# A change to a kernel

A Trainium2 kernel in raw Bass. Each change is traced through the code before it is run; then its result is given, and at the end why.

## The inputs

From the reference program:

~~~python
kernel_name = 'mk_macaron_d1_jaxref_r4_ead143'
_drawn_inputs = setup_inputs
def setup_inputs(seed: int=0):
    np.random.seed(seed)
    _w = jnp.asarray
    def _L0_attn_setup():
        import jax, jax.numpy as jnp
        import numpy as np
        B, T, D, H = (1, 1024, 256, 16)
        HD = D // H
        W_LOCAL = 64
        N_GLOBAL = 64
        key = jax.random.key(seed)
        ks = jax.random.split(key, 7)
        s = 0.02
        return {'hidden_states': jax.random.normal(ks[0], (B, T, D), dtype=jnp.float32), 'Wqkv': jax.random.normal(ks[1], (D, 3 * D), dtype=jnp.float32) * s, 'bqkv': jnp.zeros((3 * D,), dtype=jnp.float32), 'Wout': jax.random.normal(ks[2], (D, D), dtype=jnp.float32) * s, 'bout': jnp.zeros((D,), dtype=jnp.float32), 'Wg': jax.random.normal(ks[3], (D, 1), dtype=jnp.float32) * s, 'bg': jnp.zeros((1,), dtype=jnp.float32)}
    _L0_attn_in = _L0_attn_setup()
    def _L0_ffn_setup():
        import jax, jax.numpy as jnp
        import numpy as np
        import math
        EMBED_DIM = 256
        FFN_DIM = 1024
        N_EXPERTS = 8
        TOP_K = 2
        CAP_FACTOR = 1.25
        key = jax.random.key(seed)
        k0, k1, k2, k3 = jax.random.split(key, 4)
        B, S = (4, 512)
        x = jax.random.normal(k0, (B, S, EMBED_DIM), dtype=jnp.float32)
        Wr = jax.random.normal(k1, (EMBED_DIM, N_EXPERTS), dtype=jnp.float32) * 0.02
        W1 = jax.random.normal(k2, (N_EXPERTS, EMBED_DIM, FFN_DIM), dtype=jnp.float32) * 0.02
        W2 = jax.random.normal(k3, (N_EXPERTS, FFN_DIM, EMBED_DIM), dtype=jnp.float32) * 0.02
        return {'x': x, 'Wr': Wr, 'W1': W1, 'W2': W2}
    _L0_ffn_in = _L0_ffn_setup()
    _d = {'L0_attn_hidden_states': _L0_attn_in['hidden_states'], 'L0_attn_Wqkv': _L0_attn_in['Wqkv'], 'L0_attn_bqkv': _L0_attn_in['bqkv'], 'L0_attn_Wout': _L0_attn_in['Wout'], 'L0_attn_bout': _L0_attn_in['bout'], 'L0_attn_Wg': _L0_attn_in['Wg'], 'L0_attn_bg': _L0_attn_in['bg'], 'L0_ffn_Wr': _L0_ffn_in['Wr'], 'L0_ffn_W1': _L0_ffn_in['W1'], 'L0_ffn_W2': _L0_ffn_in['W2']}
    _x0 = _d['L0_attn_hidden_states']
    _d['L0_attn_hidden_states'] = jax.random.normal(jax.random.fold_in(jax.random.key(seed), 1), (4, 2048, 256), dtype=_x0.dtype)
    del _x0
    return _d
def setup_inputs(seed=0):
    import zlib
    import numpy as np
    out = dict(_drawn_inputs(seed))
    spreads = {'L0_attn_bqkv': (0.0, 0.1), 'L0_attn_bout': (0.0, 0.1)}
    factors = {'L0_attn_Wqkv': 6.934, 'L0_attn_Wg': 8.0}
    for name, (base, spread) in spreads.items():
        noise = np.random.default_rng([zlib.crc32(name.encode()), seed]).standard_normal(out[name].shape)
        drawn = base * np.exp(spread * noise) if base else spread * noise
        out[name] = jnp.asarray(drawn.astype(out[name].dtype))
    for name, factor in factors.items():
        out[name] = (out[name] * factor).astype(out[name].dtype)
    return out
~~~

## The kernel

This version passes the check below. Parts that the changes do not touch are left out, as marked.

~~~python
import concourse.bass as bass
from concourse import mybir
from contextlib import ExitStack
FP32, FP16, BF16, I32 = mybir.dt.float32, mybir.dt.float16, mybir.dt.bfloat16, mybir.dt.int32
ALU = mybir.AluOpType
ACT = mybir.ActivationFunctionType
AX = mybir.AxisListType
P = 128
BATCH, SEQ, D = 4, 2048, 256
TOK = BATCH * SEQ
HEADS, HD = 16, 16
PAIRS = HEADS // 2
WINDOW = 64
N_GLOBAL = 64
EXPERTS, FFN, TOP_K = 8, 1024, 2
CAP = -(-TOK * TOP_K * 5 // (4 * EXPERTS))
EPS = 1e-5
KD = D // P
KF = FFN // P
GROUP = 4
GTOK = GROUP * P
GROUPS = TOK // GTOK
SLOTS = 256
HALVES = SLOTS // P
TILES = (TOK * TOP_K + EXPERTS * (SLOTS - 1)) // SLOTS
FULL_TILES = TOK * TOP_K // SLOTS
LIST_PAD = EXPERTS * TOK
SEQP = SEQ + 2 * WINDOW
QT = 64
SPAN = 4 * QT
# ... lines 31 to 34 left out
VW = 2 * (HD + 1)
VROW = PAIRS * 2 * VW
WORDS = 4
# ... lines 38 to 43 left out
class Memory:
    semaphores = []
    def __init__(self, nc, ctx, phase):
        self.nc, self.ctx, self.phase = nc, ctx, phase
    def sb(self, name, shape, dt=FP32):
        return self.ctx.enter_context(self.nc.sbuf_tensor(f"{self.phase}_{name}", shape, dt))
    def ps(self, name, shape=(P, 512), dt=FP32):
        return self.ctx.enter_context(self.nc.psum_tensor(f"{self.phase}_{name}", list(shape), dt))
    def sem(self, name):
        s = self.ctx.enter_context(self.nc.semaphore(f"{self.phase}_{name}"))
        self.semaphores.append(s)
        return s
    def lasting_sem(self, name):
        return self.ctx.enter_context(self.nc.semaphore(name))
class Chain:
    def __init__(self, eng, sem, base=0):
        self.eng, self.sem, self.base, self.n = eng, sem, base, 0
    def __call__(self, ins):
        self.n += 1
        ins.then_inc(self.sem, 1)
        self.eng.wait_ge(self.sem, self.base + self.n)
def clear_semaphores(nc):
    with nc.Block() as block:
        @block.gpsimd
        def _(pool):
            for s in Memory.semaphores:
                pool.sem_clear(s)
    Memory.semaphores.clear()
def constants(m):
# ... lines 73 to 76 left out
    c["first"] = m.sb("first", [P, EXPERTS])
    c["base"] = m.sb("base", [P, EXPERTS])
    c["token"] = m.sb("token", [P, GROUP])
    c["power"] = m.sb("power", [P, GROUP])
    c["count"] = m.sb("count", [P, EXPERTS])
    c["start_of"] = m.sb("start_of", [1, TILES], I32)
# ... lines 83 to 88 stand in the diff
            c[name] = [[m.lasting_sem(f"{name}_{b}{h}") for h in range(HALVES)] for b in range(2)]
    c["w1"] = m.sb("w1", [P, EXPERTS, 2, KD * FFN], FP16)
    c["w2"] = m.sb("w2", [P, EXPERTS, 2, KF * D], FP16)
# ... lines 92 to 106 left out
def set_constants(pool, c, const_set):
    link = Chain(pool, const_set)
    link(pool.memset(c["ident"][:, :], 0.0))
    link(pool.affine_select(out=c["ident"][:, :], in_=c["ident"][:, :], compare_op=ALU.not_equal, fill=1.0,
                            base=0, pattern=[[-1, P]], channel_multiplier=1))
    link(pool.memset(c["power"][:, :], -0.5))
    link(pool.iota(c["first"][:, :], pattern=[[-1, EXPERTS]], base=EXPERTS, channel_multiplier=0,
                   allow_small_or_imprecise_dtypes=True))
    link(pool.iota(c["base"][:, :], pattern=[[TOK, EXPERTS]], base=0, channel_multiplier=0,
                   allow_small_or_imprecise_dtypes=True))
    link(pool.memset(c["ident16"][:, :], 0.0))
    link(pool.affine_select(out=c["ident16"][:, :], in_=c["ident16"][:, :], compare_op=ALU.not_equal, fill=1.0,
                            base=0, pattern=[[-1, P]], channel_multiplier=1))
    return link
def set_mask(link, pool, c):
    link(pool.memset(c["mask"][:, :, :], 0.0))
    for half in (0, QT):
        rows = slice(half, half + QT)
        left, right = c["mask"][rows, 0, :], c["mask"][rows, 1, :]
        link(pool.affine_select(out=left, in_=left, compare_op=ALU.is_ge, fill=MASKED,
# ... lines 127 to 136 stand in the diff
    xnT = [m.sb(f"xnT{b}", [P, KD, GTOK]) for b in two]
    wr = m.sb("wr", [P, KD, EXPERTS])
    before = m.sb("before", [P, P], BF16)
# ... lines 140 to 155 left out
    slot = m.sb("slot", [P, 2, GROUP])
# ... lines 157 to 159 left out
    psT = [m.ps(f"psT{k}") for k in range(KD)]
# ... lines 161 to 173 left out
    counts_i = m.sb("counts_i", [1, EXPERTS], I32)
    tiles_of = m.sb("tiles_of", [1, EXPERTS])
    last = m.sb("last", [1, EXPERTS])
# ... lines 177 to 190 left out
        zero32 = zeros[:, 0:2 * D].bitcast(FP32)
        fill_set, list_filled, filled, copied = (
            m.sem("fill_set"), m.sem("list_filled"), m.sem("filled"), m.sem("copied"))
# ... lines 194 to 202 left out
        one_row = m.sb("one_row", [1, P], FP16)
# ... lines 204 to 214 left out
    def exists(g):
        return 0 <= g < GROUPS
    with nc.Block() as block:
        @block.sync
        def _(sp):
# ... lines 220 to 246 left out
            def copy_x(g):
                rows = slice(g * GTOK, (g + 1) * GTOK)
                sp.dma_start(acc_d[rows, :].rearrange("(p j) d -> p (j d)", p=P),
                             x_src[rows, :].rearrange("(p j) d -> p (j d)", p=P)).then_inc(copied, 16)
            def fill_lists(name, done):
# ... lines 252 to 254 left out
                sp.dma_start(scratch[name][LIST_PAD:LIST_PAD + SLOTS, :].rearrange("(p s) e -> p s e", p=1),
                             empty[0:1, :, :]).then_inc(done, 16)
# ... lines 257 to 266 stand in the diff
                for side in (0, SEQP - WINDOW):
                    for r in range(2 * D // P):
                        sp.dma_start(ks[r, :, :, side:side + WINDOW], zk).then_inc(filled, 16)
                        n += 1
                    sp.dma_start(vs[side:side + WINDOW, :, :],
                                 zeros[0:WINDOW, :].rearrange("p (b n) -> p b n", b=BATCH)).then_inc(filled, 16)
                    sp.dma_start(scratch["padk"][0:1, side:side + WINDOW], padk[0:1, 0:WINDOW]).then_inc(filled, 16)
                    n += 2
                sp.dma_start(scratch["padk"][0:1, WINDOW:WINDOW + SEQ].rearrange("a (p s) -> (a p) s", p=16),
                             zeros[0:16, 0:SEQ // 16]).then_inc(filled, 16)
# ... lines 277 to 502 left out
        def _(dve):
# ... lines 504 to 566 left out
                    link(dve.tensor_tensor(key[:, :, :], key[:, :, :], over(c["first"]), ALU.mult))
# ... lines 568 to 600 left out
                    dve.tensor_scalar(entry[b][:, k, :, 0], c["token"][:, :], float(g * GTOK), None, ALU.add)
# ... lines 602 to 604 left out
            def step(g):
# ... lines 606 to 621 left out
                if g == -2:
# ... lines 623 to 625 left out
                    dve.tensor_copy(run[:, :], c["base"][:, :]).then_inc(counted, 1)
# ... lines 627 to 629 left out
            link(dve.tensor_tensor(c["count"][:, :], run[:, :], c["base"][:, :], ALU.subtract))
            count = c["count"][0:1, :]
            link(dve.tensor_reduce(most[:, :], count, AX.X, ALU.max))
            link(dve.tensor_scalar(c["over_cap"][:, :], most[:, :], float(cap), None, ALU.is_gt))
            link(dve.tensor_scalar(counts_i[:, :], count, float(SLOTS - 1), None, ALU.add))
# ... lines 635 to 640 stand in the diff
            for e in range(EXPERTS - 1):
                link(dve.tensor_scalar(past[:, :], tile[:, :], last[:, e:e + 1], None, ALU.is_ge))
                link(dve.tensor_tensor(expert[:, :], expert[:, :], past[:, :], ALU.add))
# ... lines 644 to 655 left out
def capacity_phase(nc, ctx, c, scratch, which, cap=CAP):
    m = Memory(nc, ctx, f"cap{which}")
    over_cap, iotas = c["over_cap"], m.sem("iotas")
    S = TOK * EXPERTS // P
# ... lines 660 to 664 left out
    one_row = m.sb("one_row", [P, S])
    same = m.sb("same", [P, P])
    earlier = m.sb("earlier", [P, P])
    bit = m.sb("bit", [P, 1], I32)
    one_i = m.sb("one_i", [P, 1], I32)
# ... lines 670 to 675 left out
    entries_in, entries_out = m.sem("entries_in"), m.sem("entries_out")
    rows_ready, sums_ready = m.sem("rows_ready"), m.sem("sums_ready")
    search, gates_done = m.sem("search"), m.sem("gates_done")
    pool_links = 8
    lists = scratch[f"list{which}"][0:LIST_PAD, :].rearrange("(p s) e -> p s e", p=P)
# ... lines 681 to 700 stand in the diff
            with dve.If(flag > 0):
                s = Chain(dve, search)
                dve.wait_ge(iotas, pool_links)
                dve.wait_ge(entries_in, 16)
                s(dve.tensor_copy(gates[:, :], entries[:, :, 1].bitcast(FP32)))
                s(dve.memset(floor_i[:, :], 0))
                s(dve.memset(bit[:, :], 1 << (SEARCH_BITS - 1)))
                with dve.Fori(0, SEARCH_BITS) as i:
                    t = Chain(dve, search, 3 + i * SEARCH_LINKS)
                    t(dve.tensor_tensor(guess[:, :], floor_i[:, :], bit[:, :], ALU.bitwise_or))
                    dve.tensor_scalar(above[:, :], gates[:, :], guess[:, :].bitcast(FP32), None, ALU.is_ge, ALU.add,
                                      accum_out=in_row[:, 0:1]).then_inc(rows_ready, 1)
                    dve.wait_ge(sums_ready, i + 1)
                    t(dve.tensor_scalar(enough[:, :], ps[:, 0:1], float(cap), -1.0, ALU.is_ge, ALU.mult))
                    t(dve.tensor_tensor(enough[:, :], enough[:, :], bit[:, :], ALU.bitwise_and))
                    t(dve.tensor_tensor(floor_i[:, :], floor_i[:, :], enough[:, :], ALU.bitwise_or))
                    t(dve.tensor_tensor(bit[:, :], bit[:, :], one_i[:, :], ALU.logical_shift_right))
                    assert t.n == SEARCH_LINKS
                s = Chain(dve, search, 3 + SEARCH_BITS * SEARCH_LINKS)
                level = floor_i[:, :].bitcast(FP32)
                s(dve.tensor_scalar(above[:, :], gates[:, :], level, None, ALU.is_gt, ALU.add,
                                    accum_out=in_row[:, 0:1]))
                s(dve.tensor_scalar(equal[:, :], gates[:, :], level, None, ALU.is_equal, ALU.add,
                                    accum_out=in_row[:, 1:2]))
                dve.sem_inc(rows_ready, 1)
                dve.wait_ge(sums_ready, SEARCH_BITS + 1)
                s(dve.tensor_scalar(room[:, :], ps[:, 0:1], -1.0, float(cap), ALU.mult, ALU.add))
                s(dve.tensor_tensor(room[:, :], room[:, :], ps[:, 1:2], ALU.subtract))
                s(dve.tensor_tensor_scan(rank[:, :], one_row[:, :], equal[:, :], 0.0, ALU.mult, ALU.add))
                s(dve.scalar_tensor_tensor(equal[:, :], rank[:, :], room[:, :], equal[:, :], ALU.is_le, ALU.mult))
                s(dve.tensor_tensor(above[:, :], above[:, :], equal[:, :], ALU.add))
                s(dve.tensor_tensor(entries[:, :, 1].bitcast(FP32), gates[:, :], above[:, :], ALU.mult))
                dve.sem_inc(gates_done, 1)
        @block.tensor
        def _(pe):
            flag = pe.value_load(over_cap[0:1, 0:1], min_val=0, max_val=1)
            with pe.If(flag > 0):
                with pe.Fori(0, SEARCH_BITS) as i:
                    pe.wait_ge(rows_ready, i + 1)
                    pe.matmul(ps[:, 0:1], same[:, :], in_row[:, 0:1], start=True, stop=True).then_inc(sums_ready, 1)
                pe.wait_ge(rows_ready, SEARCH_BITS + 1)
                pe.matmul(ps[:, 0:1], same[:, :], in_row[:, 0:1], start=True, stop=True)
                pe.matmul(ps[:, 1:2], earlier[:, :], in_row[:, 1:2], start=True, stop=True).then_inc(sums_ready, 1)
        @block.sync
        def _(sp):
            flag = sp.value_load(over_cap[0:1, 0:1], min_val=0, max_val=1)
            with sp.If(flag > 0):
                sp.dma_start(entries[:, :, :], lists).then_inc(entries_in, 16)
# ... lines 749 to 757 stand in the diff
    source = [m.sb(f"source{b}", [P, HALVES], I32) for b in two]
    entry = [m.sb(f"entry{b}", [P, HALVES, WORDS], I32) for b in two]
    x = [m.sb(f"x{b}", [P, HALVES, D]) for b in two]
# ... lines 761 to 763 left out
    psT = m.ps("psT")
    psH = [m.ps(f"psH{f}") for f in range(PAIRS_F)]
    psY = [m.ps(f"psY{b}") for b in two]
    def both(name):
        return [m.sem(f"{name}{b}") for b in two]
# ... lines 769 to 771 left out
    x_in, added = c[f"x_in{which}"], c[f"added{which}"]
# ... lines 773 to 778 stand in the diff
                body(2 * i + b, i, b)
# ... lines 780 to 787 left out
    with nc.Block() as block:
        @block.sync
        def _(sp):
            def load_entries(dst, n, done):
                start = sp.value_load(c["start_of"][0:1, bass.ds(n, 1)], min_val=0, max_val=LIST_PAD)
                sp.dma_start(dst[:, :, :],
                             list_d[bass.ds(start, SLOTS), :].rearrange("(h p) e -> p h e", p=P)).then_inc(done, 16)
            def tile(n, i, b):
                if follows(n, 2):
                    sp.wait_ge(normal[b], i + 1)
                    load_entries(wanted[b], n + 2, wanted_in[b])
                for h in two:
                    sp.wait_ge(added[b][h], 16 * i)
# ... lines 801 to 806 stand in the diff
            def gather(i, b):
# ... lines 808 to 830 left out
            def landed(n):
                for t in (n - 1, n):
                    for h in two:
                        pool.wait_ge(added[t % 2][h], 16 * (t // 2 + 1))
# ... lines 835 to 840 stand in the diff
        @block.tensor
        def _(pe):
# ... lines 843 to 851 left out
            def tile(n, i, b):
# ... lines 853 to 873 left out
                for h in two:
                    for f in range(KF):
# ... lines 876 to 878 left out
                        for wh, hh in terms:
                            ins = pe.matmul(psY[b][:, h * D:(h + 1) * D], hT[b][hh][:, f, h * P:(h + 1) * P],
                                            w2[:, wh, f * D:(f + 1) * D],
# ... lines 882 to 888 stand in the diff
            def normalise(i, b, h):
# ... lines 890 to 923 left out
        def _(dve):
            def sources(i, b):
                dve.wait_ge(wanted_in[b], 16 * i + 16)
                for h in two:
                    dve.wait_ge(x_in[b][h], 16 * i)
                dve.tensor_scalar(source[b][:, :], wanted[b][:, :, 0], TOK - 1, None,
                                  ALU.bitwise_and).then_inc(source_ready[b], 1)
            def tokens_lo(i, b):
                dve.wait_ge(xT_hi[b], i + 1)
                dve.tensor_tensor(xT[b][1][:, :, :].rearrange("p k n -> p (k n)"), psT[:, :],
                                  xT[b][0][:, :, :].rearrange("p k n -> p (k n)"),
                                  ALU.subtract).then_inc(xT_lo[b], 1)
            def tile(n, i, b):
                for f2 in range(PAIRS_F):
                    dve.wait_ge(h_hi[f2], n + 1)
                    dve.scalar_tensor_tensor(
                        hT[b][1][:, 2 * f2:2 * f2 + 2, :].rearrange("p f n -> p (f n)"), psH[f2][:, :], 0.0,
                        hT[b][0][:, 2 * f2:2 * f2 + 2, :].rearrange("p f n -> p (f n)"),
                        ALU.max, ALU.subtract).then_inc(h_lo[f2], 1)
                if follows(n, 1):
# ... lines 944 to 952 stand in the diff
    two = range(2)
    NG = 3 * D + 1
    W_COLUMNS = ((0, D, W_ATT), (D, 2 * D, W_ATT * SCORE_SCALE), (2 * D, NG, W_ATT))
# ... lines 956 to 968 left out
    qk = [m.sb(f"qk{b}", [P, 4, 2, GTOK], FP16) for b in two]
# ... lines 970 to 973 left out
    psT = [m.ps(f"psT{k}") for k in range(KD)]
# ... lines 975 to 985 left out
    qk_out, v_out, gate_out = both("qk_out"), both("v_out"), both("gate_out")
    v_sum, v_ready, v_hi, v_rows = both("v_sum"), both("v_ready"), both("v_hi"), both("v_rows")
    exp_ready, gate_ready = both("exp_ready"), both("gate_ready")
    turns = GROUPS // 2
# ... lines 990 to 992 left out
    with nc.Block() as block:
        @block.sync
        def _(sp):
# ... lines 996 to 1000 left out
            sp.dma_start(bias_v[:, :], weights["bqkv"][2 * D:3 * D].partition_broadcast(P)).then_inc(w_in, 16)
            sp.dma_start(bias_g[:, :], weights["bg"].partition_broadcast(P)).then_inc(w_in, 16)
            def load(i, s):
                i, b = group_turn(i, s)
                sp.wait_ge(xn_ready[b], i)
                sp.dma_start(x[b][:, :, :], group(scratch["acc1"], 2 * i + b)).then_inc(x_in[b], 16)
            def store(i, s):
                i, b = group_turn(i, s)
# ... lines 1009 to 1023 stand in the diff
                sp.wait_ge(gate_ready[b], i + 1)
                sp.dma_start(group(scratch["gate"], 2 * i + b), gate[b][:, :, :]).then_inc(gate_out[b], 16)
            def step(i, s):
                if group_exists(i, s + 3):
                    load(i, s + 3)
                if group_exists(i, s):
# ... lines 1030 to 1036 stand in the diff
        def _(pool):
            for b in two:
# ... lines 1039 to 1076 left out
        def _(act):
# ... lines 1078 to 1089 left out
            def high(i, s):
                i, b = group_turn(i, s)
                act.wait_ge(turned[b], i + 1)
                for k in range(KD):
                    ins = act.activation(xT[b][0][:, k, :], psT[k][:, :], ACT.Copy)
# ... lines 1095 to 1101 stand in the diff
                                   bias=bias_qk[:, n:n + 1]).then_inc(qk_hi[n % 2], 1)
            def gates(i, s):
# ... lines 1104 to 1241 left out
def attention_phase(nc, ctx, c, scratch):
    m = Memory(nc, ctx, "att")
    two, four = range(2), range(4)
    TILES_S = SPAN // QT
    DUOS_S = TILES_S * PAIRS // 2
    BODY = 2 * DUOS_S
    TURNS = SPANS // 2
# ... lines 1249 to 1254 stand in the diff
    v1 = [m.sb(f"v1{b}", [P, TILES_S, VROW], FP16) for b in two]
    vg = [m.sb(f"vg{b}", [P, VROW], FP16) for b in two]
# ... lines 1257 to 1262 left out
    prob32 = [m.sb(f"prob32{b}", [P, 4 * P]) for b in two]
    probT = [[m.sb(f"probT{b}{h}", [P, 4, P], FP16) for h in two] for b in four]
    share = [m.sb(f"share{b}", [P, 4, 2]) for b in two]
# ... lines 1266 to 1268 left out
    psT = [m.ps(f"psT{b}", [P, 4, P]) for b in two]
    psO = [m.ps(f"psO{b}", [P, 512]) for b in two]
    GLOBAL = 2 * LOCAL
    def both(name):
        return [m.sem(f"{name}{b}") for b in two]
    def each(name):
        return [m.sem(f"{name}{b}") for b in four]
    pad_ready, q_cleared, k_cleared, v_cleared = (
        m.sem("pad_ready"), m.sem("q_cleared"), m.sem("k_cleared"), m.sem("v_cleared"))
    q_in, k_in, gate_in, v_in, stored = both("q_in"), both("k_in"), both("gate_in"), both("v_in"), both("stored")
    scored, exped, used = each("scored"), each("exped"), each("used")
    peaked, lowered, exped_g = both("peaked"), both("lowered"), both("exped_g")
# ... lines 1281 to 1287 stand in the diff
        return s >= 0 and (not isinstance(i, int) or i * BODY + s < TURNS * BODY)
    def use(i, s, buffers):
# ... lines 1290 to 1295 stand in the diff
        batch = i // (SEQ // SPAN // 2)
        tok = 2 * SPAN * i + SPAN * b
# ... lines 1298 to 1307 left out
    with nc.Block() as block:
        @block.gpsimd
        def _(pool):
            link = Chain(pool, pad_ready)
            link(pool.memset(pad_rows[:, :], 0.0))
            link(pool.affine_select(out=pad_rows[:, :], in_=pad_rows[:, :], compare_op=ALU.not_equal, fill=PAD_Q,
                                    base=-PARTS * HD, pattern=[[-QT, 2]], channel_multiplier=1))
# ... lines 1315 to 1332 stand in the diff
                if s % DUOS_S == 1:
                    pool.wait_ge(stored[sb], 32 * i)
                pool.wait_ge(taken[half], use(i, s, 4) + 1)
                sums = parts[half][:, :, :, :].rearrange("p (w u) g n -> p u w g n", u=2)
                pool.tensor_tensor(out[sb][:, t, :, half, :, :], sums[:, :, :, 0, :], sums[:, :, :, 1, :],
# ... lines 1338 to 1344 stand in the diff
        @block.sync
        def _(sp):
            sp.wait_ge(k_cleared, 2)
            qs = scratch["qs"].rearrange("(r a n) t -> a n r t", a=2, n=2 * HD)
            ks = scratch["ks"].rearrange("(r a n) t -> a n r t", a=2, n=2 * HD)
            vs = scratch["vs"]
            def load_keys(i, b):
# ... lines 1352 to 1359 stand in the diff
                                     ks[a][of, :, bass.ds(global_keys, N_GLOBAL)]).then_inc(k_in[b], 16)
                        n += 2
                    r0 = QT * a + PARTS * HD
                    sp.dma_start(k[b][r0:r0 + 1, :, 0:SPAN_K],
                                 scratch["padk"][0:1, bass.ds(at, SPAN_K)].unsqueeze(1).to_broadcast(
                                     [1, PAIRS, SPAN_K])).then_inc(k_in[b], 16)
                    n += 1
                assert n == K_LOADS, n
            def load_queries(i, b):
# ... lines 1369 to 1376 stand in the diff
                tok, first, _, global_keys = places(i, b)
                for t in two:
# ... lines 1379 to 1382 left out
                for u in two:
                    rows, cols = slice(QT * u, QT * u + QT), slice(u * VROW // 2, (u + 1) * VROW // 2)
# ... lines 1385 to 1428 left out
        def _(pe):
# ... lines 1430 to 1448 left out
            def turn(i, s):
                i, s = duo(i, s)
# ... lines 1451 to 1460 stand in the diff
                             c["ident"][:, :]).then_inc(turned[b], 1)
            def values(i, s):
                i, s = duo(i, s)
                sb, t, r = where(s)
                b, bank = s % 2, s // 2 % 2
                if s % DUOS_S == 0:
# ... lines 1467 to 1473 stand in the diff
                fixed = vg[sb][:, :].rearrange("p (r h n) -> p r h n", r=PAIRS, h=2)
                terms = ((0, 0), (0, 1), (1, 0))
# ... lines 1476 to 1497 left out
        @block.scalar
# ... lines 1499 to 1514 stand in the diff
                act.wait_ge(lowered[s // 2 % 2], use(i, s, 4) + 1)
                if reused(i, s):
                    act.wait_ge(turned[s % 2], use(i, s, 2) - 1)
# ... lines 1518 to 1543 left out
        def _(dve):
# ... lines 1545 to 1560 left out
            def lower_global(i, s):
# ... lines 1562 to 1564 left out
                if reused(i, s):
                    dve.wait_ge(turned[0], use(i, s, 2) - 1)
                dve.tensor_tensor(probG[b][:, :, :, :], scores_global(s),
                                  peak[b][:, :, :].unsqueeze(3).to_broadcast([P, 2, 2, N_GLOBAL]),
# ... lines 1569 to 1594 stand in the diff
                _, _, b, n, sums = bank_of(i, s)
                dve.wait_ge(shared[b], n + 1)
                dve.wait_ge(added[b], n)
                for a in two:
                    rows, cols = slice(QT * a, QT * a + QT), slice((HD + 1) * a, (HD + 1) * a + HD)
# ... lines 1600 to 1602 left out
            def step(i, s):
# ... lines 1604 to 1609 left out
                if exists(i, s + 8):
# ... lines 1611 to 1641 stand in the diff
    dram("padk", [1, SEQP], FP16)
    dram("gate", [TOK, 2])
    dram("att", [TOK, D])
    dram("x2", [TOK, D])
    weights = dict(wqkv=wqkv, bqkv=bqkv, wout=wout, bout=bout, wg=wg, bg=bg, wr=wr, w1=w1, w2=w2)
    with ExitStack() as ctx:
        c = constants(Memory(nc, ctx, "const"))
# ... lines 1649 to 1665 stand in the diff
    import numpy as np
# ... lines 1667 to 1670 left out
    for name in _INS:
        a = np.ascontiguousarray(inputs[name])
        arrays[f"in_{name}"] = a
        args.append(nc.dram_tensor(f"in_{name}", a.shape, mybir.dt.from_np(a.dtype), kind="ExternalInput").ap())
# ... lines 1675 to 1678 left out
~~~

## The check

Each version is built for the chip and then run in the instruction-level simulator with its race detector on. The run must end, and the outputs must be finite and agree with the reference within bounds. A version can fail by a data race, a semaphore race, a deadlock, NaN or inf, wrong values, a read of memory that it has not written, or a refusal by the build. The simulator fills memory that was never written with NaN and refuses most reads of bytes that still belong to an earlier tile.

## Change 1, to the kernel above

~~~diff
--- before.py
+++ after.py
@@ -83,6 +83,7 @@
     c["expert_of"] = m.sb("expert_of", [1, TILES], I32)
     c["over_cap"] = m.sb("over_cap", [1, 1], I32)
     c["in_use"] = m.sb("in_use", [1, TILES], I32)
+    c["tail_of"] = m.sb("tail_of", [1, EXPERTS], I32)
     c["list_out"] = [m.lasting_sem(f"list_out{b}") for b in range(2)]
     for w in (1, 2):
         for name in (f"x_in{w}", f"added{w}"):
@@ -127,10 +128,10 @@
                                 base=0, pattern=[[1, QT]], channel_multiplier=-1))
         link(pool.affine_select(out=right, in_=right, compare_op=ALU.is_ge, fill=MASKED,
                                 base=0, pattern=[[-1, QT]], channel_multiplier=1))
-def router_phase(nc, ctx, c, scratch, which, x_src, weights, cap=CAP):
+def router_phase(nc, ctx, c, scratch, which, x_src, acc_d, weights, cap=CAP):
     m = Memory(nc, ctx, f"route{which}")
     first_time = which == 1
-    acc_d, list_d = scratch[f"acc{which}"], scratch[f"list{which}"]
+    list_d = scratch[f"list{which}"]
     two = range(2)
     x = [m.sb(f"x{b}", [P, GROUP, D]) for b in range(X_BUFS)]
     xn = [m.sb(f"xn{b}", [P, GROUP, D]) for b in range(XN_BUFS)]
@@ -257,10 +258,9 @@
                 return LIST_FILLS
             def fill():
                 n = fill_lists("list2", filled)
-                for name in ("acc1", "acc2"):
-                    for h in range(HALVES):
-                        sp.dma_start(scratch[name][TOK + h * P:TOK + (h + 1) * P, :], zero32).then_inc(filled, 16)
-                        n += 1
+                for h in range(HALVES):
+                    sp.dma_start(scratch["acc1"][TOK + h * P:TOK + (h + 1) * P, :], zero32).then_inc(filled, 16)
+                    n += 1
                 ks = scratch["ks"].rearrange("(r p) (b t) -> r p b t", p=P, b=BATCH)
                 zk = zeros[:, 0:BATCH * WINDOW].rearrange("p (b t) -> p b t", b=BATCH)
                 vs = scratch["vs"].rearrange("(b t) n -> t b n", b=BATCH)
@@ -635,6 +635,11 @@
             link(dve.tensor_scalar(counts_i[:, :], counts_i[:, :], SLOTS.bit_length() - 1, None,
                                    ALU.arith_shift_right))
             link(dve.tensor_copy(tiles_of[:, :], counts_i[:, :]))
+            link(dve.tensor_copy(counts_i[:, :], count))
+            link(dve.tensor_scalar(counts_i[:, :], counts_i[:, :], SLOTS.bit_length() - 1, None,
+                                   ALU.arith_shift_right))
+            link(dve.scalar_tensor_tensor(c["tail_of"][:, :], counts_i[:, :], float(SLOTS), c["base"][0:1, :],
+                                          ALU.mult, ALU.add))
             link(dve.tensor_tensor_scan(last[:, :], ones[:, :], tiles_of[:, :], 0.0, ALU.mult, ALU.add))
             link(dve.memset(expert[:, :], 0.0))
             link(dve.memset(begin[:, :], 0.0))
@@ -681,20 +686,22 @@
     with nc.Block() as block:
         @block.gpsimd
         def _(pool):
-            link = Chain(pool, iotas)
-            for t, least in ((same, 0), (earlier, 1)):
-                v = t[:, :].rearrange("p (e r) -> p e r", r=P // EXPERTS)
-                link(pool.memset(t[:, :], 1.0))
-                link(pool.affine_select(out=v, in_=v, compare_op=ALU.is_ge, fill=0.0, base=0,
-                                        pattern=[[-(P // EXPERTS), EXPERTS], [0, P // EXPERTS]],
-                                        channel_multiplier=1))
-                end = P // EXPERTS - 1 if least == 0 else -1
-                link(pool.affine_select(out=v, in_=v, compare_op=ALU.is_ge, fill=0.0, base=end,
-                                        pattern=[[P // EXPERTS, EXPERTS], [least, P // EXPERTS]],
-                                        channel_multiplier=-1))
-            link(pool.memset(one_row[:, :], 1.0))
-            link(pool.memset(one_i[:, :], 1))
-            assert link.n == pool_links, link.n
+            flag = pool.value_load(over_cap[0:1, 0:1], min_val=0, max_val=1)
+            with pool.If(flag > 0):
+                link = Chain(pool, iotas)
+                for t, least in ((same, 0), (earlier, 1)):
+                    v = t[:, :].rearrange("p (e r) -> p e r", r=P // EXPERTS)
+                    link(pool.memset(t[:, :], 1.0))
+                    link(pool.affine_select(out=v, in_=v, compare_op=ALU.is_ge, fill=0.0, base=0,
+                                            pattern=[[-(P // EXPERTS), EXPERTS], [0, P // EXPERTS]],
+                                            channel_multiplier=1))
+                    end = P // EXPERTS - 1 if least == 0 else -1
+                    link(pool.affine_select(out=v, in_=v, compare_op=ALU.is_ge, fill=0.0, base=end,
+                                            pattern=[[P // EXPERTS, EXPERTS], [least, P // EXPERTS]],
+                                            channel_multiplier=-1))
+                link(pool.memset(one_row[:, :], 1.0))
+                link(pool.memset(one_i[:, :], 1))
+                assert link.n == pool_links, link.n
         @block.vector
         def _(dve):
             flag = dve.value_load(over_cap[0:1, 0:1], min_val=0, max_val=1)
@@ -749,9 +756,10 @@
                 sp.wait_ge(gates_done, 1)
                 sp.dma_start(lists, entries[:, :, :]).then_inc(entries_out, 16)
                 sp.wait_ge(entries_out, 16)
-def ffn_phase(nc, ctx, c, scratch, which, x_src):
+def ffn_phase(nc, ctx, c, scratch, which, x_src, acc_d):
     m = Memory(nc, ctx, f"ffn{which}")
-    acc_d, list_d = scratch[f"acc{which}"], scratch[f"list{which}"]
+    list_d = scratch[f"list{which}"]
+    spare_rows = acc_d.shape[0] > TOK
     two = range(2)
     PAIRS_F = KF // 2
     wanted = [m.sb(f"wanted{b}", [P, HALVES, WORDS], I32) for b in two]
@@ -773,6 +781,18 @@
     hidden = [m.sem(f"hidden{f}") for f in range(PAIRS_F)]
     h_hi = [m.sem(f"h_hi{f}") for f in range(PAIRS_F)]
     h_lo = [m.sem(f"h_lo{f}") for f in range(PAIRS_F)]
+    if not spare_rows:
+        tail = m.sb("tail", [P, EXPERTS, HALVES, WORDS], I32)
+        token = m.sb("token", [P, EXPERTS, HALVES])
+        before = m.sb("before", [P, EXPERTS, HALVES])
+        unused = m.sb("unused", [P, EXPERTS, HALVES])
+        other = m.sb("other", [P, EXPERTS, HALVES])
+        slot = m.sb("slot", [P, HALVES])
+        number = m.sb("number", [P, SLOTS])
+        under = [m.sb(f"under{b}", [P, HALVES, SLOTS], BF16) for b in two]
+        one = m.sb("one", [P, 1], BF16)
+        tail_in, tail_set, tail_out, counting = m.sem("tail_in"), m.sem("tail_set"), m.sem("tail_out"), m.sem("counting")
+        under_ready, under_summed, tail_ready = m.sem("under_ready"), m.sem("under_summed"), m.sem("tail_ready")
     def tile_loop(eng, body, between=None):
         with eng.Fori(0, FULL_TILES // 2) as i:
             for b in two:
@@ -801,6 +821,16 @@
                 load_entries(entry[b], n, entry_in[b])
             for b in two:
                 load_entries(wanted[b], b, wanted_in[b])
+            if not spare_rows:
+                tails = []
+                for e in range(EXPERTS):
+                    first = sp.value_load(c["tail_of"][0:1, e:e + 1], min_val=0, max_val=LIST_PAD)
+                    tails.append(list_d[bass.ds(first, SLOTS), :].rearrange("(h p) e -> p h e", p=P))
+                    sp.dma_start(tail[:, e, :, :], tails[e]).then_inc(tail_in, 16)
+                sp.wait_ge(tail_ready, 1)
+                for e in range(EXPERTS):
+                    sp.dma_start(tails[e], tail[:, e, :, :]).then_inc(tail_out, 16)
+                sp.wait_ge(tail_out, 16 * EXPERTS)
             tile_loop(sp, tile)
         @block.gpsimd
         def _(pool):
@@ -835,6 +865,12 @@
                 for t in range(n + 1, min(n + 3, TILES)):
                     for h in two:
                         pool.wait_ge(x_in[t % 2][h], 16 * (t // 2 + 1))
+            if not spare_rows:
+                pool.iota(slot[:, :], pattern=[[P, HALVES]], base=0, channel_multiplier=1,
+                          allow_small_or_imprecise_dtypes=True).then_inc(tail_set, 1)
+                pool.iota(number[:, :], pattern=[[1, SLOTS]], base=0, channel_multiplier=0,
+                          allow_small_or_imprecise_dtypes=True).then_inc(tail_set, 1)
+                pool.memset(one[:, :], 1.0).then_inc(tail_set, 1)
             for b in two:
                 gather(0, b)
             tile_loop(pool, tile, lambda: landed(FULL_TILES - 1))
@@ -882,7 +918,19 @@
                                             start=(f == 0 and (wh, hh) == terms[0]),
                                             stop=(f == KF - 1 and (wh, hh) == terms[-1]))
                 ins.then_inc(summed[b], 1)
+            def count_under():
+                pe.wait_ge(tail_set, 3)
+                for e in range(EXPERTS):
+                    pe.wait_ge(under_ready, e + 1)
+                    for n in two:
+                        for h in two:
+                            ins = pe.matmul(psY[1][:, e * HALVES + n:e * HALVES + n + 1],
+                                            under[e % 2][:, h, n * P:(n + 1) * P], one[:, :],
+                                            start=(h == 0), stop=(h == 1))
+                    ins.then_inc(under_summed, 1)
             turn_tokens(0, 0)
+            if not spare_rows:
+                count_under()
             tile_loop(pe, tile)
         @block.scalar
         def _(act):
@@ -944,9 +992,32 @@
                     tokens_lo(i + b, 1 - b)
                 if follows(n, 2):
                     sources(i + 1, b)
+            def fill_tails():
+                link = Chain(dve, counting)
+                dve.wait_ge(tail_set, 3)
+                dve.wait_ge(tail_in, 16 * EXPERTS)
+                link(dve.tensor_copy(token[:, :, :], tail[:, :, :, 0]))
+                link(dve.tensor_tensor(before[:, :, :], token[:, :, :],
+                                       slot[:, :].unsqueeze(1).to_broadcast([P, EXPERTS, HALVES]), ALU.subtract))
+                dve.tensor_scalar(unused[:, :, :], token[:, :, :], float(TOK), None, ALU.is_ge)
+                for e in range(EXPERTS):
+                    if e >= 2:
+                        dve.wait_ge(under_summed, e - 1)
+                    for h in two:
+                        ins = dve.tensor_scalar(under[e % 2][:, h, :], number[:, :], before[:, e, h:h + 1], None,
+                                                ALU.is_ge)
+                    ins.then_inc(under_ready, 1)
+                dve.wait_ge(under_summed, EXPERTS)
+                link(dve.tensor_tensor(other[:, :, :], psY[1][:, 0:EXPERTS * HALVES].rearrange(
+                    "p (e h) -> p e h", e=EXPERTS), slot[:, :].unsqueeze(1).to_broadcast([P, EXPERTS, HALVES]), ALU.add))
+                link(dve.tensor_tensor(other[:, :, :], other[:, :, :], token[:, :, :], ALU.subtract))
+                link(dve.tensor_tensor(other[:, :, :], other[:, :, :], unused[:, :, :], ALU.mult))
+                dve.tensor_tensor(tail[:, :, :, 0], token[:, :, :], other[:, :, :], ALU.add).then_inc(tail_ready, 1)
             for b in two:
                 sources(0, b)
             tokens_lo(0, 0)
+            if not spare_rows:
+                fill_tails()
             tile_loop(dve, tile)
 def qkv_phase(nc, ctx, c, scratch, weights):
     m = Memory(nc, ctx, "qkv")
@@ -1009,15 +1080,13 @@
                 tok = 2 * GTOK * i + GTOK * b
                 padded = tok + 2 * WINDOW * (i // (SEQ // GTOK // 2)) + WINDOW
                 for half in two:
-                    rows = scratch["qs" if half == 0 else "ks"].rearrange("(x h d) t -> h x d t", h=2, d=HD)
+                    rows = scratch["qs" if half == 0 else "ks"].rearrange("(r p h) t -> r p h t", h=2, p=P)
                     first = tok if half == 0 else padded
                     for r in range(KD):
                         n = 2 * half + r
                         sp.wait_ge(qk_hi[n % 2], 4 * i + 2 * b + n // 2 + 1)
                         sp.wait_ge(qk_lo[n % 2], 4 * i + 2 * b + n // 2 + 1)
-                        for h in two:
-                            sp.dma_start(rows[h][r * PAIRS:(r + 1) * PAIRS, :, bass.ds(first, GTOK)],
-                                         qk[b][:, n, h, :]).then_inc(qk_out[b], 16)
+                        sp.dma_start(rows[r][:, :, bass.ds(first, GTOK)], qk[b][:, n, :, :]).then_inc(qk_out[b], 16)
                 sp.wait_ge(v_rows[b], i + 1)
                 sp.dma_start(scratch["vs"][bass.ds(padded, GTOK), :].rearrange("(j p) n -> p j n", p=P),
                              vrow[b][:, :, :]).then_inc(v_out[b], 16)
@@ -1030,7 +1099,7 @@
                     store(i, s)
             group_steps(sp, 3, step)
             for b in two:
-                sp.wait_ge(qk_out[b], 128 * turns)
+                sp.wait_ge(qk_out[b], 64 * turns)
                 sp.wait_ge(v_out[b], 16 * turns)
                 sp.wait_ge(gate_out[b], 16 * turns)
         @block.gpsimd
@@ -1095,7 +1164,7 @@
                 ins.then_inc(xT_hi[b], 1)
             def queries_keys(i, s):
                 i, b = group_turn(i, s)
-                act.wait_ge(qk_out[b], 128 * i)
+                act.wait_ge(qk_out[b], 64 * i)
                 for n in range(4):
                     act.wait_ge(qk_sum[n % 2], 4 * i + 2 * b + n // 2 + 1)
                     act.activation(qk[b][:, n, 0, :], psQ[n % 2][:, :], ACT.Identity,
@@ -1249,6 +1318,8 @@
     AHEAD = 10
     PARTS = 3
     DUOS_T = PAIRS // 2
+    BY_DVE, BY_POOL = 0, 1
+    SPLIT_BY = (BY_DVE, BY_POOL)
     q = [m.sb(f"q{b}", [P, PAIRS, TILES_S, 2, QT], FP16) for b in two]
     k = [m.sb(f"k{b}", [P, PAIRS, SPAN_K + N_GLOBAL], FP16) for b in two]
     v0 = [m.sb(f"v0{b}", [P, TILES_S + 1, VROW], FP16) for b in two]
@@ -1281,7 +1352,7 @@
     inverted, shared = both("inverted"), both("shared")
     turned, kept, split, p_hi = both("turned"), both("kept"), both("split"), m.sem("p_hi")
     taken, added = both("taken"), both("added")
-    Q_LOADS, K_LOADS, V_LOADS = 2 * 2 * TILES_S, 2 * (2 * 2 + 1), 2 + 2 * 2
+    Q_LOADS, K_LOADS, V_LOADS = 2 * 2 * TILES_S, 2 * (3 * 2 + 1), 2 + 2 * 2
     def duo(i, s):
         return i + s // BODY, s % BODY
     def exists(i, s):
@@ -1290,6 +1361,11 @@
         return (BODY // buffers) * i + s // buffers
     def reused(i, s):
         return not isinstance(i, int) or i * BODY + s >= 4
+    def by(s):
+        return SPLIT_BY[s % len(SPLIT_BY)]
+    def split_so_far(i, s):
+        per_body = sum(by(n) == by(s) for n in range(BODY))
+        return per_body * i + sum(by(n) == by(s) for n in range(s))
     def where(s):
         return s // DUOS_S, s % DUOS_S // DUOS_T, s % DUOS_T
     def places(i, b):
@@ -1315,18 +1391,19 @@
             for b in two:
                 pool.memset(v1[b][:, :, :].bitcast(FP32), 0.0).then_inc(v_cleared, 1)
                 pool.memset(vg[b][:, :].bitcast(FP32), 0.0).then_inc(v_cleared, 1)
-            def split_odd(i, s):
+            def split_high(i, s):
                 i, s = duo(i, s)
-                b = s // 2 % 2
-                pool.wait_ge(kept[1], use(i, s, 2) + 1)
+                n = split_so_far(i, s)
+                b = sum(by(m) == BY_POOL for m in range(s)) % 2
+                pool.wait_ge(kept[BY_POOL], n + 1)
                 pool.wait_ge(used[s % 4], use(i, s, 4))
                 pool.nop(nofuse=True)
                 pool.tensor_copy(probT[s % 4][0][:, :, :].rearrange("p k n -> p (k n)"),
                                  prob32[b][:, :]).then_inc(p_hi, 1)
-                pool.wait_ge(p_hi, use(i, s, 2) + 1)
+                pool.wait_ge(p_hi, n + 1)
                 pool.tensor_tensor(probT[s % 4][1][:, :, :].rearrange("p k n -> p (k n)"), prob32[b][:, :],
                                    probT[s % 4][0][:, :, :].rearrange("p k n -> p (k n)"),
-                                   ALU.subtract).then_inc(split[1], 1)
+                                   ALU.subtract).then_inc(split[BY_POOL], 1)
             def outputs(i, s):
                 i, s = duo(i, s)
                 sb, t, half = s // DUOS_S, s % DUOS_S // DUOS_T, s // 2 % 2
@@ -1338,7 +1415,9 @@
                                    ALU.add).then_inc(added[half], 1)
             def step(i, s):
                 if exists(i, s + 4):
-                    split_odd(i, s + 5)
+                    for n in (5, 4):
+                        if by(s + n) == BY_POOL:
+                            split_high(i, s + n)
                 if exists(i, s):
                     outputs(i, s + 1)
             steps(pool, step)
@@ -1352,8 +1431,9 @@
                 tok, first, at, global_keys = places(i, b)
                 n = 0
                 for a in two:
-                    for r0, parts_n in ((0, 2), (2 * HD, 1)):
-                        rows, of = slice(QT * a + r0, QT * a + r0 + parts_n * HD), slice(0, parts_n * HD)
+                    for rows, of in ((slice(QT * a, QT * a + 2 * HD, 2), slice(0, 2 * HD, 2)),
+                                     (slice(QT * a + 1, QT * a + 2 * HD, 2), slice(0, 2 * HD, 2)),
+                                     (slice(QT * a + 2 * HD, QT * a + 3 * HD), slice(1, 2 * HD, 2))):
                         sp.dma_start(k[b][rows, :, 0:SPAN_K], ks[a][of, :, bass.ds(first, SPAN_K)]
                                      ).then_inc(k_in[b], 16)
                         sp.dma_start(k[b][rows, :, SPAN_K:SPAN_K + N_GLOBAL],
@@ -1369,8 +1449,8 @@
                 tok = places(i, b)[0]
                 for t in range(TILES_S):
                     for a in two:
-                        for r0, parts_n in ((0, 1), (HD, 2)):
-                            rows, of = slice(QT * a + r0, QT * a + r0 + parts_n * HD), slice(0, parts_n * HD)
+                        for rows, of in ((slice(QT * a, QT * a + 2 * HD), slice(0, 2 * HD)),
+                                         (slice(QT * a + 2 * HD, QT * a + 3 * HD), slice(0, 2 * HD, 2))):
                             sp.dma_start(q[b][rows, :, t, a, :], qs[a][of, :, bass.ds(tok + QT * t, QT)]
                                          ).then_inc(q_in[b], 16)
             def load_values(i, b):
@@ -1451,10 +1531,10 @@
                 b = s % 2
                 pe.wait_ge(exped[s % 4], use(i, s, 4) + 1)
                 pe.wait_ge(exped_g[s // 2 % 2], use(i, s, 4) + 1)
-                if b == 0:
-                    pe.wait_ge(split[0], use(i, s, 2))
-                else:
-                    pe.wait_ge(kept[1], use(i, s, 2))
+                if not isinstance(i, int) or i * BODY + s >= 2:
+                    freed = split if by(s - 2) == BY_DVE else kept
+                    j, last = (i, s - 2) if s >= 2 else (i - 1, s - 2 + BODY)
+                    pe.wait_ge(freed[by(last)], split_so_far(j, last) + 1)
                 for n in range(3):
                     pe.transpose(psT[b][:, n, :], prob[s % 4][:, n * P:(n + 1) * P], c["ident"][:, :])
                 pe.transpose(psT[b][:, 3, :], probG[s // 2 % 2][:, b, :, :].rearrange("p u n -> p (u n)"),
@@ -1467,7 +1547,7 @@
                     pe.wait_ge(v_in[sb], 16 * V_LOADS * (i + 1))
                 if b == 0:
                     pe.wait_ge(taken[bank], use(i, s, 4))
-                pe.wait_ge(split[b], use(i, s, 2) + 1)
+                pe.wait_ge(split[by(s)], split_so_far(i, s) + 1)
                 o = psO[bank][:, b * 4 * VW:(b + 1) * 4 * VW].rearrange("p (u g n) -> p u g n", u=2, g=2)
                 rest = v1[sb][:, t, :].rearrange("p (r h n) -> p r h n", r=PAIRS, h=2)
                 whole = v0[sb][:, t:t + 2, :].rearrange("p t (r h n) -> p t r h n", r=PAIRS, h=2)
@@ -1499,16 +1579,16 @@
         def _(act):
             def keep(i, s):
                 i, s = duo(i, s)
-                b = s % 2
+                b, n = s % 2, split_so_far(i, s)
                 act.wait_ge(turned[b], use(i, s, 2) + 1)
-                if b == 0:
+                if by(s) == BY_DVE:
                     act.wait_ge(used[s % 4], use(i, s, 4))
                     dst = probT[s % 4][0][:, :, :].rearrange("p k n -> p (k n)")
                 else:
                     if reused(i, s):
-                        act.wait_ge(split[1], use(i, s, 2) - 1)
-                    dst = prob32[s // 2 % 2][:, :]
-                act.activation(dst, psT[b][:, :, :].rearrange("p k n -> p (k n)"), ACT.Copy).then_inc(kept[b], 1)
+                        act.wait_ge(split[BY_POOL], n - 1)
+                    dst = prob32[sum(by(m) == BY_POOL for m in range(s)) % 2][:, :]
+                act.activation(dst, psT[b][:, :, :].rearrange("p k n -> p (k n)"), ACT.Copy).then_inc(kept[by(s)], 1)
             def exps(i, s):
                 i, s = duo(i, s)
                 bank = s % 4
@@ -1569,26 +1649,28 @@
                                   ALU.subtract).then_inc(lowered[b], 1)
             def low(i, s):
                 i, s = duo(i, s)
-                dve.wait_ge(kept[0], use(i, s, 2) + 1)
+                dve.wait_ge(kept[BY_DVE], split_so_far(i, s) + 1)
                 dve.tensor_tensor(probT[s % 4][1][:, :, :].rearrange("p k n -> p (k n)"),
-                                  psT[0][:, :, :].rearrange("p k n -> p (k n)"),
+                                  psT[s % 2][:, :, :].rearrange("p k n -> p (k n)"),
                                   probT[s % 4][0][:, :, :].rearrange("p k n -> p (k n)"),
-                                  ALU.subtract).then_inc(split[0], 1)
+                                  ALU.subtract).then_inc(split[BY_DVE], 1)
             def bank_of(i, s):
                 i, s = duo(i, s)
                 b = s // 2 % 2
                 return where(s)[0], where(s)[1], b, use(i, s, 4), psO[b][:, 0:8 * VW].rearrange(
                     "p (u g n) -> p u g n", u=4, g=2)
+            def inverse(b):
+                return psO[b][:, 8 * VW:8 * VW + 8].rearrange("p (u g) -> p u g", u=4)
             def invert(i, s):
                 _, _, b, n, sums = bank_of(i, s)
                 dve.wait_ge(used[s % 4], n + 1)
-                dve.reciprocal(share[b][:, :, :], sums[:, :, :, HD]).then_inc(inverted[b], 1)
+                dve.reciprocal(inverse(b), sums[:, :, :, HD]).then_inc(inverted[b], 1)
             def weigh(i, s):
                 sb, t, b, n, _ = bank_of(i, s)
                 if s % DUOS_S == 1:
                     dve.wait_ge(gate_in[sb], 32 * (i + 1))
                 dve.wait_ge(inverted[b], n + 1)
-                dve.tensor_tensor(share[b][:, :, :], share[b][:, :, :],
+                dve.tensor_tensor(share[b][:, :, :], inverse(b),
                                   gate[sb][:, t, :].unsqueeze(1).to_broadcast([P, 4, 2]),
                                   ALU.mult).then_inc(shared[b], 1)
             def outputs(i, s):
@@ -1611,31 +1693,18 @@
                     lower_global(i, s + 9)
                 if exists(i, s):
                     weigh(i, s + 1)
-                if exists(i, s + 4):
+                if exists(i, s + 4) and by(s + 4) == BY_DVE:
                     low(i, s + 4)
                 if exists(i, s):
                     outputs(i, s + 1)
             steps(dve, step)
-def copy_phase(nc, ctx, scratch, out):
-    m = Memory(nc, ctx, "copy")
-    copied = m.sem("copied")
-    PIECES = 8
-    rows = TOK // PIECES
-    with nc.Block() as block:
-        @block.sync
-        def _(sp):
-            for n in range(PIECES):
-                sp.dma_start(out[n * rows:(n + 1) * rows, :].rearrange("(p r) d -> p (r d)", p=P),
-                             scratch["acc2"][n * rows:(n + 1) * rows, :].rearrange("(p r) d -> p (r d)", p=P)
-                             ).then_inc(copied, 16)
-            sp.wait_ge(copied, 16 * PIECES)
 def macaron(nc, x, wqkv, bqkv, wout, bout, wg, bg, wr, w1, w2, out):
     scratch = {}
     def dram(name, shape, dt=FP32):
         scratch[name] = nc.dram_tensor(f"scratch_{name}", shape, dt, kind="Internal").ap()
     for which in (1, 2):
-        dram(f"acc{which}", [TOK + SLOTS, D])
         dram(f"list{which}", [LIST_PAD + SLOTS, WORDS], I32)
+    dram("acc1", [TOK + SLOTS, D])
     dram("qs", [2 * D, TOK], FP16)
     dram("ks", [2 * D, BATCH * SEQP], FP16)
     dram("vs", [BATCH * SEQP, VROW], FP16)
@@ -1649,17 +1718,17 @@
         def phase(build, *args):
             with ExitStack() as inner:
                 build(nc, inner, *args)
-        phase(router_phase, c, scratch, 1, x.rearrange("b t d -> (b t) d"), weights)
+        x_rows, out_rows = x.rearrange("b t d -> (b t) d"), out.rearrange("b t d -> (b t) d")
+        phase(router_phase, c, scratch, 1, x_rows, scratch["acc1"], weights)
         phase(capacity_phase, c, scratch, 1)
-        phase(ffn_phase, c, scratch, 1, x.rearrange("b t d -> (b t) d"))
+        phase(ffn_phase, c, scratch, 1, x_rows, scratch["acc1"])
         clear_semaphores(nc)
         phase(qkv_phase, c, scratch, weights)
         phase(attention_phase, c, scratch)
         clear_semaphores(nc)
-        phase(router_phase, c, scratch, 2, scratch["acc1"], weights)
+        phase(router_phase, c, scratch, 2, scratch["acc1"], out_rows, weights)
         phase(capacity_phase, c, scratch, 2)
-        phase(ffn_phase, c, scratch, 2, scratch["x2"])
-        phase(copy_phase, scratch, out.rearrange("b t d -> (b t) d"))
+        phase(ffn_phase, c, scratch, 2, scratch["x2"], out_rows)
 _INS = ["L0_attn_hidden_states", "L0_attn_Wqkv", "L0_attn_bqkv", "L0_attn_Wout", "L0_attn_bout", "L0_attn_Wg",
         "L0_attn_bg", "L0_ffn_Wr", "L0_ffn_W1", "L0_ffn_W2"]
 def kernel(**inputs):
~~~

### Trace

1. The diff in order.
 - constants: adds `tail_of`, [1, 8] int32.
 - router: `acc_d` becomes an argument; the acc2 zero fill goes; three DVE ops compute `tail_of`.
 - capacity: the Pool constants move inside `pool.If(flag > 0)`.
 - ffn: when `acc_d` has only TOK rows, new tiles (`tail`, `token`, `before`, `unused`, `other`, `slot`, `number`, `under`, `one`), seven semaphores, a tail read and write back on SP, iotas on Pool, `count_under` on PE into `psY[1]`, `fill_tails` on DVE.
 - qkv: the `qs`/`ks` row order changes; `qk_out` goes from 128 to 64 per turn.
 - attention: `SPLIT_BY`, `split_so_far`, new K and Q load slices, K_LOADS 14, the reciprocal into `psO`.
 - macaron: acc2 and the copy phase go; phase 2 uses `out_rows`.

2. `tail_of`: for count 2000, the fp32 to int copy gives 2000, the shift by 8 gives 7, and 7*256 + base gives the start of the partial tile. `tiles_of` has already copied the earlier `counts_i`, and every op is a `link`. All values are below 2^24, so the fp32 ALU is exact. SP reads `tail_of` two phases later. This closes.

3. Capacity: could DVE wait for 8 links that Pool skipped? DVE's `wait_ge(iotas, pool_links)` is inside its own `If` on the same `over_cap`, so both run or neither does. `same`, `earlier`, `one_row` and `one_i` are shown used only under the flag. PE reads `same` after `rows_ready`, which DVE raises after its iota wait.

4. Row order in qkv. New row = r*256 + 2p + h with p = 16*pair + d. The attention view `(r a n)` has n of 32, so n = 2d + h. The sides are zeroed for all rows, whatever the order. Per (i, b) there are 4 DMAs, so 64; the Activation wait `64 * i` and the final `64 * turns` agree. The source `qk[b][:, n, :, :]` and the destination are both [128, 2, 512].

5. Products. q rows 0..31 hold hi_d at 2d and lo_d at 2d+1; rows 32..47 hold hi. k rows 0, 2, .. and 1, 3, .. both hold hi; rows 32..47 hold lo. The sums are qhi*khi, qlo*khi and qhi*klo, the three wanted terms. For a=1, `slice(65, 96, 2)` has 16 rows, as does the source. Loads per a are 3*2+1 = 7, so 14 and `assert n == K_LOADS` holds. The partition step of 2 is in dim 0 of a DMA, which is where the Trainium skill's DMA engine page says the partition is taken from.

6. Split bookkeeping. BODY = 2*16 = 32. For s=0, 1, 17, 31 `split_so_far` adds 0, 0, 8, 15 to 16*i, equal to `use(i, s, 2)`. PE `turn`: s=6 looks at s=4, count 2+1 = 3 = 6//2. At s=0 of turn i it takes (i-1, 30): 16(i-1)+15+1 = 16i. At i=0, s=0 or 1 there is no wait and both `psT` banks are fresh. The even lane waits on `split[0]`, the odd on `kept[1]`, since by(s-2) has the parity of s. `keep` waits n-1; the `prob32` index at s=1, 3, 5 is 0, 1, 0. With the even step position implied by `s + 1`, Pool takes s+5 and DVE takes s+4, in every body.

7. Reciprocal into PSUM. `8 * VW` is 272, so columns 272..279 of a 512-column bank, past the 272 columns of matmul output. DVE may write 4-byte elements there, and `weigh` has one PSUM input. Could PE be writing the same bank? `values` waits `taken[bank]` at b == 0, while DVE's `outputs` waits `shared[b]` from `weigh`; Pool's use of `parts` after `taken` places `taken` at the product. `invert` waits `used` n+1, the bank's last matmul group. The line that raises `taken` is left out, but the `taken[half]` wait before Pool reads `parts` is consistent with that. The next `weigh` rewrites `share` only after its wait on `inverted[b]`, raised by a reciprocal that DVE issues after `outputs`, so that wait covers the read.

8. The tail formula. For token t_i at slot i, `under` is 1 where j >= t_i - i, so the sum for slot j plus j is the j-th row number absent from a sorted tile. Unused entries have t at least 8192, so t - i is at least 7937 and never counts. A tail near token 7500 gives sum 0 and rows 0..255, distinct from the tile's own rows. Used entries have `unused` 0 and keep their token. The largest replacement is 255+256 = 511, in bounds of 8192.

9. Tail ordering. SP reads 8 tails (`tail_in` 128); DVE waits 128 and `tail_set` 3; `under[e % 2]` is rewritten for e=2 after `under_summed` 1, for e=7 after 6. `unused` and the h=0 compare have no increment, but VectorE is a strict FIFO and later linked ops complete before use. `tail_ready` follows the final write; SP then writes 8 regions and waits 128 before `tile_loop`. `wanted` for tiles 0 and 1 is read before the patch. With about 2048 entries per expert, `tail_of[0]` is around slot 1792 or 2048, beyond slots 0..511, so no bytes are shared; masked stale tokens would only concern the gather source.

10. `psY[1]`: each column pair h=0 start, h=1 stop finishes before the next start, so clearing the bank's bits harms no open group. DVE reads after `under_summed` 8. PE's real use of `psY[1]` in tile 1 follows the DVE `h_lo` increments, which come after `fill_tails` in the DVE queue. The output [128, 1], the bf16 operands and 0/1 values are legal and exact.

11. Deadlock at start: Pool issues its iotas before `gather(0, b)`; DVE issues `sources` before `fill_tails`; `tokens_lo(0, 0)` needs PE's `turn_tokens(0, 0)`, issued before `count_under`. SP has already queued `wanted`. No cycle appears.

12. Do zero additions to rows 0..255 collide with the first tile of the next expert? A tail of expert e now names low rows, and so does expert e+1's first tile. On hardware an accumulate overlapping another loses one. The shown `landed` waits for both previous tiles' `added` at the loop boundary; the per-tile scatter waits in Pool are left out. The ordering there is not decided by printed lines, and remains the main doubt.

13. Output path: `out_rows` has 8192 rows; router 2 writes it, ffn 2 accumulates. Tiles past the used count would name tokens at or above TOK if scattered, but `in_use` exists for them; the guard is left out. Added space in ffn is about 4 KB per partition. The `acc2` name has no remaining printed user.

14. Forecast: the layouts, counts and bank ownership close. The riskiest new access is the tail's accumulate into real rows of `out`; distinctness inside the tile closes by `other`, and order across tiles rests on the `added` waits. A pass is more likely, with a race the first alternative.

Verdict before the run: it passes the check (chance of passing: 75 in 100).

### Result

The version passed the check.

## Why change 1 passed

A near version failed with a data race:

~~~text
PsumBankConflict: PSUM bank conflict (core 0): Activation READ(att_psT0) and the earlier PE WRITE(att_psT0) both use PSUM bank 4, partitions 0-31, and nothing orders them: the earlier instruction is PE instruction #8188 and engine Activation is only synchronized with PE instructions through #8170.
Prior Instruction I-9619 :  PE Matmult out=[dt.float32@att_psT0_set+384:[[512, 128], [1, 128]]] in=[dt.float32@const_ident_set:[[128, 128], [1, 128]], dt.float32@att_probG1_set:[[256, 128], [1, 128]]] start_tensor_calc=True stop_tensor_calc=True is_transpose=True tile_size=(128, 128) tile_position=(0, 0)  update:S[att_turned0]++1
[cut]
~~~

From that version to this one:

~~~diff
--- before.py
+++ after.py
@@ -1320,5 +1320,5 @@
     DUOS_T = PAIRS // 2
     BY_DVE, BY_POOL = 0, 1
-    SPLIT_BY = (BY_DVE, BY_POOL, BY_DVE, BY_POOL, BY_DVE, BY_POOL, BY_POOL, BY_POOL)
+    SPLIT_BY = (BY_DVE, BY_POOL)
     q = [m.sb(f"q{b}", [P, PAIRS, TILES_S, 2, QT], FP16) for b in two]
     k = [m.sb(f"k{b}", [P, PAIRS, SPAN_K + N_GLOBAL], FP16) for b in two]
@@ -1532,5 +1532,5 @@
                 pe.wait_ge(exped[s % 4], use(i, s, 4) + 1)
                 pe.wait_ge(exped_g[s // 2 % 2], use(i, s, 4) + 1)
-                if reused(i, s - 2) or reused(i, s):
+                if not isinstance(i, int) or i * BODY + s >= 2:
                     freed = split if by(s - 2) == BY_DVE else kept
                     j, last = (i, s - 2) if s >= 2 else (i - 1, s - 2 + BODY)
~~~

The fragile place is PE's reuse of `psT[s % 2]`. Turn s transposes into the bank that duo s-2 used, so duo s-2 must have been read out first. The guard `if not isinstance(i, int) or i * BODY + s >= 2:` makes every trip from s=2 wait. At i=0, s=2 it waits for `split[BY_DVE]` >= 1, after both Activation's `keep` and DVE's `low` have read `psT0`. At s=3 it waits for `kept[BY_POOL]` >= 1. Only s=0 and s=1 skip, on banks not yet used.

The near version tested `reused(i, s - 2) or reused(i, s)`. `reused` is true from 4, so s=2 and s=3 also skipped the wait. Its message names PE's transpose of `att_probG1` into `att_psT0`. `probG[s // 2 % 2]` with an even s means s = 2 mod 4, and s=2 is the one such trip left unguarded. The Activation read is therefore likely `keep` of duo 0. The longer `SPLIT_BY` assigns duos 0 to 3 as here, so it does not explain this pair.

The kernel before the change waited without condition: `pe.wait_ge(split[0], use(i, s, 2))` gives 1 at s=2. The deciding rule, that a PE write and an Activation read of one bank and quadrant must be ordered, comes from the message and from the Trainium skill's PSUM page.

On a chip. No chip run of this version is shown, and a pass in the simulator leaves that open.

The trace in hindsight. The forecast was right. Step 6 decided it: it derived the counts and noted that only s=0 and s=1 skip the wait, though it never ran s=2 or s=3, the trips on which the near version fails.

Step 4, "p = 16*pair + d": it is 16*head + d, since a pair takes 64 rows of the view, that is 32 partitions. Step 8, "The largest replacement is 255+256 = 511": an unused slot leaves at most 255 used entries, so 510. Neither changes a conclusion.

Step 7 rested on the left-out line that raises `taken`, step 9 on an assumed count per expert, step 12 on left-out scatter waits, and step 13 on the left-out `in_use` guard. The pass settles the step 12 doubt for the simulator and these inputs only.

To carry over. When a per-lane wait on a double-buffered PSUM bank is rewritten with a first-trip guard, run the first trip that reuses each bank (here s=2 and s=3) and check that the guard's threshold equals the number of buffers, not that of another ring.
